# Low-rank embedding, selective state-space scan, FP8-rounded feed-forward layer with residual

A Trainium2 kernel in raw Bass, and a series of changes to it. Each change is traced through the code, then its result is given.

The kernel runs in three stages: `setup_stage` folds the weights, `scan_stage` runs the state-space scan over 16 groups of four sequences, and `ffn_stage` applies a linear layer to rounded activations and adds the scan output. Each stage gives every engine its own instruction stream, and explicit semaphores order the engines. In `ffn_stage` the 64 tiles go through eight turns of `UN = 8`, the first traced with a static index and later ones inside `Fori`, except that ScalarE's last turn is static too. Per tile, ScalarE scales `h2` into `v`, VectorE and GpSimd round it through `e`, `m`, `w` and `q`, TensorE transposes `q` into `qp`, ScalarE copies that to `qt`, TensorE multiplies into `acc`, and VectorE writes `o` for SyncE to store. Most of these buffers have two slots chosen by `j % 2`, while `h2` has eight and `o` has four, and counted waits on semaphores such as `w_ready` and `o_ready` guard production and reuse.

## The inputs

The reference program's inputs, by name, type and shape:

~~~text
x: int32 [64, 128]
L0_tok_lora_down: float32 [8000, 16]
L0_tok_lora_up: float32 [16, 1024]
L0_attn_A_log: float32 [1024, 16]
L0_attn_D: float32 [1024]
L0_attn_x_proj_w: float32 [64, 1024]
L0_attn_dt_proj_w: float32 [1024, 32]
L0_attn_dt_proj_b: float32 [1024]
L0_ffn_weight: float32 [1024, 1024]
L0_ffn_bias: float32 [1024]
~~~

## The kernel

This version passes the check below. Parts that the changes do not touch are left out, as marked.

~~~python
import concourse.bass as bass
from concourse import mybir
from contextlib import ExitStack
FP32 = mybir.dt.float32
BF16 = mybir.dt.bfloat16
I32 = mybir.dt.int32
U32 = mybir.dt.uint32
ALU = mybir.AluOpType
ACT = mybir.ActivationFunctionType
AX = mybir.AxisListType
P = 128
BATCH, SEQ = 64, 128
VOCAB, RANK = 8000, 16
DIM = 1024
STATE = 16
DTR = 32
XP = DTR + 2 * STATE
KT = DIM // P
GB = 4
GROUPS = BATCH // GB
GT = GB * SEQ
HT = KT // 2
HD = HT * P
STACK = 6 * RANK
UNITS = STATE * 2
EPS = 1e-5
FP8_MAX = 448.0
EXP_BITS = 0x7F800000
MIN_NORMAL = 2.0 ** -6
ROUND = 1.5 * 2.0 ** 20
WEIGHT_PARTS = (0, 1, 2, 0, 1, 0)
W_X = 0
W_Z = W_X + DIM
W_H = W_Z + DIM
W_D = W_H + DIM
W_G = W_D + DIM
W_BC = W_G + RANK
W_COLS = W_BC + 2 * STATE
LAG = 3
NDA, NH, NP = 2, 2, 4
F_AT = {6: 0, 9: 1}
PREP_AT = {
    0: {11: [("Z", 0)], 16: [("X", 0)], 17: [("U", 0)], 18: [("Z", 1)], 23: [("X", 1)], 24: [("U", 1)]},
    1: {7: [("E", 0)], 8: [("G", 0)], 12: [("R", 0)], 13: [("C", 0)], 14: [("Z", 0)], 18: [("X", 0)],
        19: [("U", 0)], 20: [("Z", 1)], 24: [("X", 1)], 25: [("U", 1)]},
}
PROLOGUE = [("E", 0), ("G", 0), ("R", 0), ("C", 0), ("Z", 0), ("X", 0), ("U", 0), ("Z", 1), ("X", 1), ("U", 1)]
GATHER_AT, SPLIT_AT, RSTD_AT = 2, 5, 9
Z_AT = {h: {q: u for u, jobs in PREP_AT[h].items() for kind, q in jobs if kind == "Z"} for h in (0, 1)}
ACT_AFTER = 3
def slot_plan(h, final, prep):
    plan = []
    for u in range(UNITS):
        plan.append(("S", u))
        if final and u in F_AT:
            plan.append(("F", F_AT[u]))
        if prep:
            plan += PREP_AT[h].get(u, [])
    return plan
PLAN_FIRST = slot_plan(0, False, True)
PLAN = [slot_plan(0, True, True), slot_plan(1, True, True)]
PLAN_LAST = slot_plan(1, True, False)
N0 = len(PROLOGUE)
NG = len(PLAN[0]) + len(PLAN[1])
assert N0 % 2 == 0 and NG % 2 == 0 and UNITS % NP == 0 and UNITS % NH == 0 and UNITS % NDA == 0
def static(g, value):
    return isinstance(g, int) and g == value
def slot_at(g, h, kind, arg):
    if static(g, 0) and h == 0:
        return 2 + PLAN_FIRST.index((kind, arg))
    if static(g, GROUPS - 1) and h == 1:
        return len(PLAN[0]) + PLAN_LAST.index((kind, arg))
    return (len(PLAN[0]) if h else 0) + PLAN[h].index((kind, arg))
def slot_no(g, h, kind, arg):
    return g * NG + (N0 - 2 + slot_at(g, h, kind, arg))
def slot_side(g, h, kind, arg):
    return slot_at(g, h, kind, arg) % 2
TAIL = slot_no(GROUPS - 1, 1, "S", UNITS - 1) + 1
def setup_stage(nc, d, s):
    with ExitStack() as ctx:
        sb = lambda name, shape, dt: ctx.enter_context(nc.sbuf_tensor(name, shape, dt))
        pb = lambda name, shape, dt: ctx.enter_context(nc.psum_tensor(name, shape, dt))
        sem = lambda name: ctx.enter_context(nc.semaphore(name))
        ids = sb("ids", [P, BATCH], I32)
        idf = sb("idf", [P, 3, BATCH], FP32)
        araw = sb("araw", [P, KT, STATE], FP32)
        drow = sb("drow", [RANK, DIM], FP32)
# ... lines 88 to 99 left out
        p_z = pb("p_z", [P, DIM], FP32)
        ids_in, u_in, a_in, w_in, d_in = (sem(n) for n in ("ids_in", "u_in", "a_in", "w_in", "d_in"))
        ident_ok, zero_ok, uc_ok, uct_done, uct_ok = (sem(n) for n in ("ident_ok", "zero_ok", "uc_ok", "uct_done", "uct_ok"))
        m_done, m_ok, z_done, part_ok, stacked = (sem(n) for n in ("m_done", "m_ok", "z_done", "part_ok", "stacked"))
        a_exp, dve_chain = sem("a_exp"), sem("dve_chain")
        block = ctx.enter_context(nc.Block())
        @block.sync
        def _(sp):
            sp.dma_start(w16[:, W_H:W_H + DIM], d["lora_up"]).then_inc(u_in, 16)
            sp.dma_start(xpw[:, :, :], d["xp_wT"].rearrange("(k p) n -> p k n", p=P)).then_inc(w_in, 16)
            sp.dma_start(dtw[:, :], d["dt_wT"]).then_inc(w_in, 16)
            sp.dma_start(drow[:, :], d["D"].to_broadcast([RANK, DIM])).then_inc(d_in, 16)
            sp.dma_start(s["dtb"][:, :], d["dt_b"]).then_inc(d_in, 16)
            for i in range(3):
                sp.wait_ge(part_ok, i + 1)
                for c, which in enumerate(WEIGHT_PARTS):
                    if which == i:
                        sp.dma_start(s["wst"][c * RANK:(c + 1) * RANK, :], part[:, i, :]).then_inc(stacked, 16)
            sp.wait_ge(stacked, 16 * len(WEIGHT_PARTS))
            sp.wait_ge(d_in, 32)
        @block.gpsimd
        def _(pool):
            nc.gpsimd.memset(s["ident"][:, :], 0.0).then_inc(zero_ok, 1)
            pool.wait_ge(zero_ok, 1)
            nc.gpsimd.affine_select(out=s["ident"][:, :], in_=s["ident"][:, :], compare_op=ALU.not_equal, fill=1.0,
                                    base=0, pattern=[[-1, P]], channel_multiplier=1).then_inc(ident_ok, 1)
        @block.scalar
        def _(act):
            act.dma_start(ids[:, :], d["x"]).then_inc(ids_in, 16)
            act.dma_start(araw[:, :, :], d["A_log"].rearrange("(k p) n -> p k n", p=P)).then_inc(a_in, 16)
            act.wait_ge(a_in, 16)
            nc.scalar.activation(s["aneg"][:, :, :], araw[:, :, :], ACT.Exp).then_inc(a_exp, 1)
        @block.tensor
        def _(pe):
            pe.wait_ge(ident_ok, 1)
            pe.wait_ge(uc_ok, 1)
            for k in range(KT):
                last = nc.tensor.transpose(p_ut[:, k * RANK:(k + 1) * RANK], w16[:, W_X + k * P:W_X + (k + 1) * P],
                                           s["ident"][0:RANK, 0:RANK])
            last.then_inc(uct_done, 1)
            pe.wait_ge(uct_ok, 1)
            pe.wait_ge(w_in, 32)
            for k in range(KT):
                nc.tensor.matmul(p_g[0:RANK, 0:RANK], uct[:, k, :], uct[:, k, :], start=k == 0, stop=k == KT - 1)
            for k in range(KT):
                nc.tensor.matmul(p_bc[0:RANK, 0:2 * STATE], uct[:, k, :], xpw[:, k, DTR:XP], start=k == 0, stop=k == KT - 1)
            for k in range(KT):
                last = nc.tensor.matmul(p_m[0:DTR, 0:RANK], xpw[:, k, 0:DTR], uct[:, k, :], start=k == 0, stop=k == KT - 1)
            last.then_inc(m_done, 1)
            pe.wait_ge(m_ok, 1)
            for j in range(2):
                last = nc.tensor.matmul(p_z[0:RANK, j * 512:(j + 1) * 512], mdt[:, :], dtw[:, j * 512:(j + 1) * 512],
                                        start=True, stop=True)
            last.then_inc(z_done, 1)
        @block.vector
        def _(dve):
            chain = [0]
            def link(ins):
                chain[0] += 1
                ins.then_inc(dve_chain, 1)
                dve.wait_ge(dve_chain, chain[0])
            dve.wait_ge(u_in, 16)
            link(nc.vector.reduce_sum(usum[:, 0:1], w16[:, W_H:W_H + DIM], axis=AX.X))
            link(nc.vector.tensor_scalar(usum[:, 1:2], usum[:, 0:1], -1.0 / DIM, None, ALU.mult))
            nc.vector.tensor_scalar(w16[:, W_X:W_X + DIM], w16[:, W_H:W_H + DIM], usum[:, 1:2], None, ALU.add).then_inc(uc_ok, 1)
            dve.wait_ge(uct_done, 1)
            nc.vector.tensor_copy(uct[:, :, :], p_ut[:, 0:KT * RANK].rearrange("p (k n) -> p k n", k=KT)).then_inc(uct_ok, 1)
            dve.wait_ge(ids_in, 16)
            link(nc.vector.tensor_copy(idf[:, 0, :], ids[:, :]))
            link(nc.vector.tensor_scalar(idf[:, 1, :], idf[:, 0, :], 0.0, float(VOCAB), ALU.is_lt, ALU.mult))
            link(nc.vector.tensor_tensor(idf[:, 2, :], idf[:, 0, :], idf[:, 1, :], ALU.add))
            nc.vector.tensor_scalar(s["idx"][:, :], idf[:, 2, :], 0.0, float(VOCAB - 1), ALU.max, ALU.min)
            dve.wait_ge(a_exp, 1)
            nc.vector.tensor_scalar(s["aneg"][:, :, :], s["aneg"][:, :, :], -1.0, None, ALU.mult)
            dve.wait_ge(d_in, 32)
            nc.vector.tensor_tensor(w16[:, W_D:W_D + DIM], w16[:, W_X:W_X + DIM], drow[:, :], ALU.mult)
            dve.wait_ge(m_done, 1)
            nc.vector.tensor_copy(mdt[:, :], p_m[0:DTR, 0:RANK]).then_inc(m_ok, 1)
            nc.vector.tensor_scalar(w16[:, W_G:W_G + RANK], p_g[0:RANK, 0:RANK], 1.0 / DIM, None, ALU.mult)
            nc.vector.tensor_copy(w16[:, W_BC:W_COLS], p_bc[0:RANK, 0:2 * STATE])
            dve.wait_ge(z_done, 1)
            link(nc.vector.tensor_copy(w16[:, W_Z:W_Z + DIM], p_z[0:RANK, :]))
            nc.vector.tensor_copy(part[:, 0, :], w16[:, :]).then_inc(part_ok, 1)
            dve.wait_ge(part_ok, 1)
            link(nc.vector.tensor_tensor(rest[:, :], w16[:, :], part[:, 0, :], ALU.subtract))
            nc.vector.tensor_copy(part[:, 1, :], rest[:, :]).then_inc(part_ok, 1)
            dve.wait_ge(part_ok, 2)
            nc.vector.tensor_tensor(part[:, 2, :], rest[:, :], part[:, 1, :], ALU.subtract).then_inc(part_ok, 1)
def scan_stage(nc, d, s):
    with ExitStack() as ctx:
        sb = lambda name, shape, dt: ctx.enter_context(nc.sbuf_tensor(name, shape, dt))
        pb = lambda name, shape, dt: ctx.enter_context(nc.psum_tensor(name, shape, dt))
        sem = lambda name: ctx.enter_context(nc.semaphore(name))
# ... lines 193 to 238 left out
        CHAIN = 14
        wraw = [ring[:, :, :, :].rearrange("p a b c -> p (a b c)").rearrange("p (k n) -> p k n", n=DIM)
                for ring in (v, ps)]
        def prep_slot(g, h, kind, arg):
            if isinstance(g, int) and g < 0:
                return PROLOGUE.index((kind, arg)), PROLOGUE.index((kind, arg)) % 2
            return slot_no(g, h, kind, arg), slot_side(g, h, kind, arg)
        def jobs(h, u, last):
            got = PREP_AT[h].get(u, [])
            return [] if last and h == 1 else got
        def z_no(g, h, q):
            return q if isinstance(g, int) and g < 0 else g * 4 + (2 + 2 * h + q)
        def unit_no(g, h, u):
            return g * (2 * UNITS) + (h * UNITS + u)
        def back(g, h, u, n):
            u -= n
            if u < 0:
                u += UNITS
                g, h = (g - 1, 1) if h == 0 else (g, 0)
            if isinstance(g, int) and g < 0:
                return None
            return g, h, u
        def groups(engine, body):
            body(0, False)
            with engine.Fori(1, GROUPS - 1) as g:
                body(g, False)
            body(GROUPS - 1, True)
        @block.sync
        def _(sp):
            def c_job(g, ahead):
                no, _ = prep_slot(g, 1, "C", 0)
                sp.wait_ge(slot_read, no + 1)
                sp.dma_start(d["c"][bass.ds(ahead, 1), :, :].rearrange("o n t -> (o n) t"),
                             ct[:, :]).then_inc(c_stored, 16)
                sp.wait_ge(c_stored, ahead * 16 + 16)
                for c in range(4):
                    if not (isinstance(g, int) and g < 0):
                        sp.wait_ge(p_ready, unit_no(g, 1, 8 * c + 7) + 1)
                    sp.dma_start(cbc[:, 4 * c:4 * c + 4, :],
                                 d["c"][bass.ds(ahead, 1), 4 * c:4 * c + 4, :].rearrange("o n t -> o (n t)")
                                 .to_broadcast([P, 4 * GT])).then_inc(c_loaded[c], 16)
            def h2_job(g, h, gp, hp):
                for bp in range(2):
                    fno = (gp * 2 + hp) * 2 + bp
                    sp.wait_ge(h2o_ready, fno + 1)
                    sp.dma_start(h2v[:, bass.ds(gp * GB + 2 * bp, 2), hp * HD:(hp + 1) * HD],
                                 h2o[:, bp, :, :]).then_inc(h2_stored[bp], 16)
            def body(g, last):
                if not (isinstance(g, int) and g == 0):
                    h2_job(g, 0, g - 1, 1)
                h2_job(g, 1, g, 0)
                if not last:
                    c_job(g, g + 1)
            wv = d["ffn_wT"].rearrange("(a k p) n -> a p k n", p=P, a=2)
            for i in range(2):
                sp.dma_start(wraw[i], wv[i]).then_inc(w_in, 16)
            c_job(-1, 0)
            groups(nc.sync, body)
            h2_job(GROUPS, 0, GROUPS - 1, 1)
            for bp in range(2):
                sp.wait_ge(h2_stored[bp], 16 * 2 * GROUPS)
        @block.gpsimd
        def _(pool):
            def ids_job(ahead):
                nc.gpsimd.tensor_copy(idcur[:, :], s["idx"][:, bass.ds(ahead * GB, GB)]).then_inc(pool_chain, 1)
            def gather_job():
                for b in range(GB):
                    nc.gpsimd.indirect_dma_start(
                        out=eraw[:, b, :], out_offset=None, in_=d["lora_down"],
                        in_offset=bass.IndirectOffsetOnAxis(ap=idcur[:, b:b + 1], axis=0)).then_inc(gathered, 16)
            def split(src, i, ahead, c):
                at = ahead * CHAIN + c
# ... lines 311 to 321 left out
            def split_job(ahead):
                pool.wait_ge(gathered, ahead * (16 * GB) + 16 * GB)
                split(eraw[:, :, :], 0, ahead, 1)
# ... lines 325 to 343 left out
            def cmul(g, h, u):
                n, q = u // 2, u % 2
                sno = slot_no(g, h, "S", u)
                if n % 4 == 0 and q == 0 and h == 0:
                    pool.wait_ge(c_loaded[n // 4], g * 16 + 16)
                pool.wait_ge(slot_read, sno + 1)
                b = back(g, h, u, NP)
                if b:
                    pool.wait_ge(r_done, unit_no(*b) + 1)
                nc.gpsimd.tensor_tensor(ps[:, u % NP, :, :], hs[:, u % NH, :].rearrange("p (j t) -> p j t", j=2),
                                        cbc[:, n:n + 1, :].to_broadcast([P, 2, GT]), ALU.mult).then_inc(p_ready, 1)
            def body(g, last):
                for h in range(2):
                    for u in range(UNITS):
                        if h == 1 and u == GATHER_AT and not last:
                            pool.wait_ge(pool_chain, g * CHAIN + (CHAIN + 1))
                        cmul(g, h, u)
                        if last and h == 1:
                            continue
                        if h == 1 and u == GATHER_AT - 1:
                            ids_job(g + 1)
                        if h == 1 and u == GATHER_AT:
                            gather_job()
                        if h == 1 and u == SPLIT_AT:
                            split_job(g + 1)
                        if h == 1 and u == RSTD_AT:
                            rstd_job(g + 1)
# ... lines 371 to 381 left out
        @block.scalar
        def _(act):
            def softplus_job(g, h, q):
                z = z_no(g, h, q)
                act.wait_ge(z_ready, z + 1)
                nc.scalar.activation(ez[:, :, :], ez[:, :, :], ACT.Exp).then_inc(e_ready, 1)
                act.wait_ge(e_ready, z + 1)
                nc.scalar.activation(ez[:, :, :], ez[:, :, :], ACT.Ln, bias=1.0).then_inc(sp_ready, 1)
            def b_mul(g, h, n):
                b = back(g, h, 2 * n, 4)
                if b:
                    act.wait_ge(slot_full, slot_no(b[0], b[1], "S", b[2] + 1) + 1)
                for i in range(GB):
                    m = nc.scalar.activation(v[:, n % 2, i, :], ut[:, h, i, :], ACT.Copy, scale=bcur[:, i, n:n + 1])
                m.then_inc(v_ready, 1)
            def exp_a(g, h, u):
                n, q = u // 2, u % 2
                b = back(g, h, u, NDA)
                if b:
                    act.wait_ge(slot_read, slot_no(b[0], b[1], "S", b[2]) + 1)
                for j in range(2):
                    t = 2 * q + j
                    m = nc.scalar.activation(
                        da[:, u % NDA, j, :].rearrange("p (b t) -> p b t", b=GB)[:, :, 1:SEQ],
                        dtt[:, h, t, :].rearrange("p (b t) -> p b t", b=GB)[:, :, 1:SEQ],
                        ACT.Exp, scale=s["aneg"][:, h * HT + t, n:n + 1])
                m.then_inc(da_ready, 1)
            def body(g, last):
                for h in range(2):
                    if h == 0:
                        no = slot_no(g - 1, 1, "C", 0) if not isinstance(g, int) or g > 0 else PROLOGUE.index(("C", 0))
                        act.wait_ge(slot_read, no + 1)
                        if not static(g, 0):
                            act.wait_ge(v_ready, g * (2 * STATE))
                        nc.scalar.activation(bcur[:, :, :], bnext[:, :, :], ACT.Copy).then_inc(bcur_ready, 1)
                        act.wait_ge(bcur_ready, g + 1)
                    if h == 1:
                        no = slot_no(g, 0, "U", 1)
                    else:
                        no = slot_no(g - 1, 1, "U", 1) if not isinstance(g, int) or g > 0 else PROLOGUE.index(("U", 1))
                    act.wait_ge(slot_read, no + 1)
                    for u in range(UNITS):
                        if u % 2 == 0:
                            b_mul(g, h, u // 2)
                        exp_a(g, h, u)
                        if last and h == 1:
                            continue
                        for q in range(2):
                            if u == Z_AT[h][q] + ACT_AFTER:
                                softplus_job(g, h, q)
            nc.scalar.preload_act_table_set("natural_log_exp_and_others")
            for q in range(2):
                softplus_job(-1, 1, q)
            act.wait_ge(zero_ok, 1)
            act.wait_ge(wq_ok, KT)
            groups(nc.scalar, body)
        @block.tensor
        def _(pe):
            def free_slot(no):
                if isinstance(no, int) and no < 2:
                    return
                pe.wait_ge(slot_read, no - 1)
# ... lines 444 to 454 left out
            def reduce_n(g, h, u):
                n, q = u // 2, u % 2
                pe.wait_ge(p_ready, unit_no(g, h, u) + 1)
                for j in range(2):
                    m = nc.tensor.matmul(yp[:, 2 * q + j, :], ident[:, :], ps[:, u % NP, j, :],
                                         start=False, stop=n == STATE - 1)
                m.then_inc(r_done, 1)
            def residual(g, h, q):
                if not (isinstance(g, int) and g == 0 and h == 0):
                    pe.wait_ge(y_read, g * 4 + (2 * h + q - 1))
                for j in range(2):
                    c = (h * HT + 2 * q + j) * P
                    nc.tensor.matmul(yp[:, 2 * q + j, :], wst[:, W_H + c:W_H + c + P], et[:, 0, :], start=True, stop=False)
                    nc.tensor.matmul(yp[:, 2 * q + j, :], wst[:, W_D + c:W_D + c + P], et[:, 1, :], start=False, stop=False)
            def h2_trans(no, side, bp, yno):
                free_slot(no)
                pe.wait_ge(y_read, yno)
                for b in range(2):
                    for t in range(HT):
                        m = nc.tensor.transpose(slot[:, side, b * HD + t * P:b * HD + (t + 1) * P],
                                                h2t[:, t, (2 * bp + b) * P:(2 * bp + b + 1) * P], ident[:, :])
                m.then_inc(slot_full, 1)
            def prep(g, h, kind, arg, ahead):
# ... lines 478 to 507 left out
                m.then_inc(slot_full, 1)
            def body(g, last):
                for h in range(2):
                    first = isinstance(g, int) and g == 0 and h == 0
                    for u in range(UNITS):
                        trans(g, h, u)
                        if u in (LAG, LAG + 1):
                            residual(g, h, u - LAG)
                        b = back(g, h, u, LAG)
                        if b:
                            reduce_n(*b)
                        if u in F_AT and not first:
                            bp = F_AT[u]
                            h2_trans(slot_no(g, h, "F", bp), slot_side(g, h, "F", bp), bp, g * 4 + 2 * h)
                        for kind, arg in jobs(h, u, last):
                            prep(g, h, kind, arg, g + 1)
# ... lines 524 to 537 left out
        def _(dve):
# ... lines 539 to 547 left out
            def y_out(g, h, q):
                dve.wait_ge(r_done, unit_no(g, h, UNITS - 2 + q) + 1)
                nc.vector.tensor_copy(h2t[:, 2 * q:2 * q + 2, :], yp[:, 2 * q:2 * q + 2, :]).then_inc(y_read, 1)
# ... lines 551 to 560 left out
            def h2_stats(no, bp, g, h):
                tile = g * GB + 2 * bp
                dve.wait_ge(slot_read, no + 1)
                for b in range(2):
                    nc.vector.bn_stats(s["stats"][:, bass.ds(tile + b, 1), h, :].rearrange("p o f -> p (o f)"), h2o[:, bp, b, :])
                nc.vector.tensor_reduce(s["hmin"][:, bass.ds(tile, 2), h], h2o[:, bp, :, :], AX.X, ALU.min).then_inc(h2o_ready, 1)
            def prep(g, h, kind, arg, ahead):
                no, side = prep_slot(g, h, kind, arg)
# ... lines 569 to 608 left out
                m.then_inc(slot_read, 1)
            def body(g, last):
                for h in range(2):
                    first = isinstance(g, int) and g == 0 and h == 0
                    gp, hp = (g - 1, 1) if h == 0 else (g, 0)
                    for u in range(UNITS):
                        scan(g, h, u)
                        if not first and u in (LAG - 2, LAG - 1):
                            y_out(gp, hp, u - (LAG - 2))
                        if u in F_AT and not first:
                            bp = F_AT[u]
                            h2_out(slot_no(g, h, "F", bp), slot_side(g, h, "F", bp), bp, gp, hp)
                        if u - 1 in F_AT and not first:
                            bp = F_AT[u - 1]
                            h2_stats(slot_no(g, h, "F", bp), bp, gp, hp)
                        for kind, arg in jobs(h, u, last):
                            prep(g, h, kind, arg, g + 1)
            nc.vector.tensor_copy(identb[:, :], ident[:, :])
            nc.vector.memset(ones[:, :], 1.0).then_inc(ones_ok, 1)
            for c in range(NDA):
                z0 = nc.vector.memset(da[:, c, :, :].rearrange("p j (b t) -> p (j b) t", t=SEQ)[:, :, 0:1], 0.0)
            z0.then_inc(zero_ok, 1)
            chain = [0]
            def link(ins):
                chain[0] += 1
                ins.then_inc(dve_chain, 1)
                dve.wait_ge(dve_chain, chain[0])
# ... lines 636 to 644 left out
            def round_weight(k):
                wk = wraw[k // 4][:, k % 4, :]
                link(nc.vector.tensor_scalar(wk, wk, wabs[:, 3:4], None, ALU.mult))
                link(nc.vector.tensor_scalar(wexp[:, :].bitcast(I32), wk.bitcast(I32), EXP_BITS, None, ALU.bitwise_and))
                link(nc.vector.tensor_scalar(wexp[:, :], wexp[:, :], MIN_NORMAL, ROUND, ALU.max, ALU.mult))
                link(nc.vector.tensor_tensor(wk, wk, wexp[:, :], ALU.add))
                nc.vector.tensor_tensor(s["wq"][:, k, :], wk, wexp[:, :], ALU.subtract).then_inc(wq_ok, 1)
                dve.wait_ge(wq_ok, k + 1)
            for i, (kind, arg) in enumerate(PROLOGUE):
                prep(-1, 1, kind, arg, 0)
                if i < KT:
                    round_weight(i)
            groups(nc.vector, body)
            for q in range(2):
                y_out(GROUPS - 1, 1, q)
            for bp in range(2):
                h2_out(TAIL + bp, bp, bp, GROUPS - 1, 1)
                h2_stats(TAIL + bp, bp, GROUPS - 1, 1)
def ffn_stage(nc, d, s):
    with ExitStack() as ctx:
        sb = lambda name, shape, dt: ctx.enter_context(nc.sbuf_tensor(name, shape, dt))
        pb = lambda name, shape, dt: ctx.enter_context(nc.psum_tensor(name, shape, dt))
        sem = lambda name: ctx.enter_context(nc.semaphore(name))
        UN = 8
        OP = 4
        TURNS = BATCH // UN
        ms = sb("ms", [P, 4, BATCH], FP32)
        dev = sb("dev", [P, BATCH, 4], FP32)
        mean = sb("mean", [P, BATCH], FP32)
        std = sb("std", [P, BATCH], FP32)
        rstd = sb("rstd", [P, BATCH], FP32)
        ext = sb("ext", [P, 2, BATCH], FP32)
        sc = sb("sc", [P, BATCH], FP32)
        nb = sb("nb", [P, BATCH], FP32)
        cm = sb("cm", [P, 4], FP32)
        row = sb("row2", [1, P], FP32)
        ones = sb("ones2", [1, P], FP32)
        identb = sb("identb", [P, P], BF16)
        wq = s["wq"]
        brow = sb("brow", [1, 2, DIM], FP32)
        bpart = sb("bpart", [1, 3, DIM], BF16)
        bst = sb("bst", [3, DIM], BF16)
        ones3 = sb("ones3", [3, P], BF16)
        h2 = sb("h2_in", [P, UN, DIM], FP32)
        v = sb("v2", [P, 2, DIM], FP32)
        e = sb("e2", [P, DIM], FP32)
        m = sb("m2", [P, 2, DIM], FP32)
        w = sb("w2", [P, 2, DIM], FP32)
        q = sb("q2", [P, 2, DIM], BF16)
        qt = sb("qt", [P, 2, KT, P], BF16)
        o = sb("o", [P, OP, DIM], FP32)
        p_m = pb("p_m", [P, 512], FP32)
        qp = pb("qp", [P, 2, KT * P], BF16)
        acc = pb("acc", [P, 2, DIM], FP32)
        names = ("identb_ok bias_in var_ok std_ok cm_ok row_done max_ok bc_done ones_ok scale_ok dve_chain h2_used "
                 "v_ready hb_ready q_ready qp_ready qt_ready acc_ready o_ready").split()
        (identb_ok, bias_in, var_ok, std_ok, cm_ok, row_done, max_ok, bc_done, ones_ok, scale_ok, dve_chain, _,
         v_ready, hb_ready, q_ready, qp_ready, qt_ready, acc_ready, o_ready) = (sem("f_" + n) for n in names)
        h2_in = [sem(f"f_h2_in{j}") for j in range(UN)]
        o_out = [sem(f"f_o_out{j}") for j in range(OP)]
        e_done = sem("f_e_done")
        m_ready, w_ready, bpart_ok, bst_in, ones3_ok = (sem("f_" + n) for n in ("m_ready", "w_ready", "bpart_ok", "bst_in", "ones3_ok"))
        block = ctx.enter_context(nc.Block())
        h2v = d["h2"].rearrange("(b p) c -> p b c", p=P)
        ov = d["out"].rearrange("(b p) c -> p b c", p=P)
        def turns(engine, body):
            body(0)
            with engine.Fori(1, TURNS) as i:
                body(i)
        @block.sync
        def _(sp):
            sp.dma_start(brow[:, 0, :], d["ffn_b"]).then_inc(bias_in, 16)
            sp.wait_ge(bpart_ok, 1)
            for i in range(3):
                sp.dma_start(bst[i:i + 1, :], bpart[:, i, :]).then_inc(bst_in, 16)
            def body(i):
                for j in range(UN):
                    sp.wait_ge(o_ready, i * UN + (j + 1))
                    sp.dma_start(ov[:, bass.ds(i * UN + j, 1), :].rearrange("p o c -> p (o c)"), o[:, j % OP, :]).then_inc(o_out[j % OP], 16)
            turns(nc.sync, body)
            for j in range(OP):
                sp.wait_ge(o_out[j], 16 * (BATCH // OP))
        @block.gpsimd
        def _(pool):
            def body(i):
                for j in range(UN):
                    pool.wait_ge(m_ready, i * UN + (j + 1))
                    if not (static(i, 0) and j < 2):
                        pool.wait_ge(q_ready, i * UN + (j - 1))
                    nc.gpsimd.tensor_tensor(w[:, j % 2, :], v[:, j % 2, :], m[:, j % 2, :], ALU.add).then_inc(w_ready, 1)
            turns(nc.gpsimd, body)
        @block.scalar
        def _(act):
            def load(i, j):
                act.dma_start(h2[:, j, :], h2v[:, bass.ds(i * UN + j, 1), :].rearrange("p o c -> p (o c)")).then_inc(h2_in[j], 16)
            for j in range(4):
                load(0, j)
            act.wait_ge(var_ok, 1)
            nc.scalar.activation(std[:, :], ms[:, 1, :], ACT.Sqrt).then_inc(std_ok, 1)
            act.wait_ge(scale_ok, 1)
            def qt_copy(i, j):
                act.wait_ge(qp_ready, i * UN + (j + 1))
                if not (static(i, 0) and j < 2):
                    act.wait_ge(acc_ready, i * UN + (j - 1))
                nc.scalar.activation(qt[:, j % 2, :, :], qp[:, j % 2, :].rearrange("p (k t) -> p k t", k=KT),
                                     ACT.Copy).then_inc(qt_ready, 1)
            def body(i, last=False):
                for j in range(UN):
                    act.wait_ge(h2_in[j], i * 16 + 16)
                    if not (static(i, 0) and j < 2):
                        act.wait_ge(w_ready, i * UN + (j - 1))
                    nc.scalar.activation(v[:, j % 2, :], h2[:, j, :], ACT.Identity, bias=nb[:, bass.ds(i * UN + j, 1)],
                                         scale=sc[:, bass.ds(i * UN + j, 1)]).then_inc(v_ready, 1)
                    if not (static(i, 0) and j < 2):
                        qt_copy(*((i, j - 2) if j >= 2 else (i - 1, j + UN - 2)))
                    if not (static(i, 0) and j < 4):
                        act.wait_ge(o_ready, i * UN + (j - 3))
                    if j < 4:
                        load(i, j + 4)
                    elif not last:
                        load(i + 1, j - 4)
            def first_and_last(body):
                body(0)
                with nc.scalar.Fori(1, TURNS - 1) as i:
                    body(i)
                body(TURNS - 1, True)
            first_and_last(body)
            qt_copy(TURNS - 1, UN - 2)
            qt_copy(TURNS - 1, UN - 1)
        @block.tensor
        def _(pe):
            pe.wait_ge(cm_ok, 1)
            nc.tensor.transpose(p_m[0:1, 0:P], cm[:, 0:1], s["ident"][:, :]).then_inc(row_done, 1)
            pe.wait_ge(ones_ok, 1)
            pe.wait_ge(max_ok, 1)
            nc.tensor.matmul(p_m[:, P:P + 1], ones[0:1, :], row[0:1, 0:1], start=True, stop=True).then_inc(bc_done, 1)
            pe.wait_ge(identb_ok, 1)
            def transposes(i, j):
                pe.wait_ge(q_ready, i * UN + (j + 1))
                if not (static(i, 0) and j < 2):
                    pe.wait_ge(qt_ready, i * UN + (j - 1))
                for k in range(KT):
                    t = nc.tensor.transpose(qp[:, j % 2, k * P:(k + 1) * P], q[:, j % 2, k * P:(k + 1) * P], identb[:, :])
                t.then_inc(qp_ready, 1)
            def products(i, j):
                pe.wait_ge(qt_ready, i * UN + (j + 1))
                if not (static(i, 0) and j < 2):
                    pe.wait_ge(o_ready, i * UN + (j - 1))
                for n in range(2):
                    for k in range(KT):
                        nc.tensor.matmul(acc[:, j % 2, n * HD:(n + 1) * HD], qt[:, j % 2, k, :],
                                         wq[:, k, n * HD:(n + 1) * HD], start=k == 0, stop=False)
                    if static(i, 0) and j == 0 and n == 0:
                        pe.wait_ge(bst_in, 48)
                        pe.wait_ge(ones3_ok, 1)
                    t = nc.tensor.matmul(acc[:, j % 2, n * HD:(n + 1) * HD], ones3[:, :], bst[:, n * HD:(n + 1) * HD],
                                         start=False, stop=True)
                t.then_inc(acc_ready, 1)
            def body(i):
                for j in range(UN):
                    transposes(i, j)
                    if not (static(i, 0) and j == 0):
                        products(*((i, j - 1) if j else (i - 1, UN - 1)))
            turns(nc.tensor, body)
            products(TURNS - 1, UN - 1)
        @block.vector
        def _(dve):
            chain = [0]
            def link(ins):
                chain[0] += 1
                ins.then_inc(dve_chain, 1)
                dve.wait_ge(dve_chain, chain[0])
            part = s["stats"][:, :, :, :].rearrange("p b h (a c) -> p b (h a) c", c=3)
            link(nc.vector.reduce_sum(ms[:, 0, :], part[:, :, :, 1], axis=AX.X))
            link(nc.vector.tensor_scalar(mean[:, :], ms[:, 0, :], 0.25, None, ALU.mult))
            link(nc.vector.tensor_tensor(dev[:, :, :], part[:, :, :, 1],
                                         mean[:, :].unsqueeze(2).to_broadcast([P, BATCH, 4]), ALU.subtract))
            link(nc.vector.tensor_tensor(dev[:, :, :], dev[:, :, :], dev[:, :, :], ALU.mult))
            link(nc.vector.scalar_tensor_tensor(dev[:, :, :], dev[:, :, :], DIM / 4.0, part[:, :, :, 2], ALU.mult, ALU.add))
            link(nc.vector.reduce_sum(ms[:, 0, :], dev[:, :, :], axis=AX.X))
            nc.vector.tensor_scalar(ms[:, 1, :], ms[:, 0, :], 1.0 / DIM, EPS, ALU.mult, ALU.add).then_inc(var_ok, 1)
            dve.wait_ge(std_ok, 1)
            link(nc.vector.reciprocal(rstd[:, :], std[:, :]))
            link(nc.vector.tensor_tensor(ext[:, 0, :], s["hmax"][:, :, 0], s["hmax"][:, :, 1], ALU.max))
# ... lines 829 to 832 left out
            link(nc.vector.tensor_tensor(ext[:, 0, :], ext[:, 0, :], rstd[:, :], ALU.mult))
            nc.vector.reduce_max(cm[:, 0:1], ext[:, 0, :], axis=AX.X).then_inc(cm_ok, 1)
            nc.vector.memset(ones[:, :], 1.0).then_inc(ones_ok, 1)
            nc.vector.tensor_copy(identb[:, :], s["ident"][:, :]).then_inc(identb_ok, 1)
            dve.wait_ge(row_done, 1)
            nc.vector.reduce_max(row[0:1, 0:1], p_m[0:1, 0:P], axis=AX.X).then_inc(max_ok, 1)
            dve.wait_ge(bc_done, 1)
            link(nc.vector.tensor_scalar(cm[:, 1:2], p_m[:, P:P + 1], 1e-12, 1.0 / FP8_MAX, ALU.max, ALU.mult))
            link(nc.vector.reciprocal(cm[:, 2:3], cm[:, 1:2]))
            link(nc.vector.tensor_tensor(cm[:, 3:4], cm[:, 1:2], s["winv"][:, :], ALU.mult))
            link(nc.vector.tensor_scalar(sc[:, :], rstd[:, :], cm[:, 2:3], None, ALU.mult))
            nc.vector.scalar_tensor_tensor(nb[:, :], mean[:, :], -1.0, sc[:, :], ALU.mult, ALU.mult).then_inc(scale_ok, 1)
            nc.vector.memset(ones3[:, :], 1.0).then_inc(ones3_ok, 1)
            link(nc.vector.reciprocal(cm[:, 2:3], cm[:, 3:4]))
            dve.wait_ge(bias_in, 16)
            link(nc.vector.tensor_scalar(brow[:, 0, :], brow[:, 0, :], cm[0:1, 2:3], None, ALU.mult))
            link(nc.vector.tensor_copy(bpart[:, 0, :], brow[:, 0, :]))
            link(nc.vector.tensor_tensor(brow[:, 1, :], brow[:, 0, :], bpart[:, 0, :], ALU.subtract))
            link(nc.vector.tensor_copy(bpart[:, 1, :], brow[:, 1, :]))
            nc.vector.tensor_tensor(bpart[:, 2, :], brow[:, 1, :], bpart[:, 1, :], ALU.subtract).then_inc(bpart_ok, 1)
            def exponent(i, j):
                dve.wait_ge(v_ready, i * UN + (j + 1))
                if not (static(i, 0) and j == 0):
                    dve.wait_ge(m_ready, i * UN + j)
                nc.vector.tensor_scalar(e[:, :].bitcast(I32), v[:, j % 2, :].bitcast(I32), EXP_BITS, None,
                                        ALU.bitwise_and).then_inc(e_done, 1)
            def constant(i, j):
                dve.wait_ge(e_done, i * UN + (j + 1))
                nc.vector.tensor_scalar(m[:, j % 2, :], e[:, :], MIN_NORMAL, ROUND, ALU.max, ALU.mult).then_inc(m_ready, 1)
            def rounded(i, j):
                dve.wait_ge(w_ready, i * UN + (j + 1))
                if not (static(i, 0) and j < 2):
                    dve.wait_ge(qp_ready, i * UN + (j - 1))
                nc.vector.tensor_tensor(q[:, j % 2, :], w[:, j % 2, :], m[:, j % 2, :], ALU.subtract).then_inc(q_ready, 1)
            def output(i, j):
                dve.wait_ge(acc_ready, i * UN + (j + 1))
                if not (static(i, 0) and j < OP):
                    dve.wait_ge(o_out[j % OP], i * (16 * UN // OP) + 16 * (j // OP))
                nc.vector.scalar_tensor_tensor(o[:, j % OP, :], acc[:, j % 2, :], cm[:, 3:4], h2[:, j, :],
                                               ALU.mult, ALU.add).then_inc(o_ready, 1)
            def body(i):
                for j in range(UN):
                    exponent(i, j)
                    if not (static(i, 0) and j < 1):
                        gi, gj = (i, j - 1) if j >= 1 else (i - 1, UN - 1)
                        rounded(gi, gj)
                    constant(i, j)
                    if not (static(i, 0) and j < 3):
                        gi, gj = (i, j - 3) if j >= 3 else (i - 1, j + UN - 3)
                        output(gi, gj)
            turns(nc.vector, body)
            rounded(TURNS - 1, UN - 1)
            output(TURNS - 1, UN - 3)
            output(TURNS - 1, UN - 2)
            output(TURNS - 1, UN - 1)
def build(nc, d):
    d["h2"] = nc.dram_tensor("h2_scratch", (BATCH * SEQ, DIM), FP32, kind="Internal").ap()
    d["c"] = nc.dram_tensor("c_scratch", (GROUPS, STATE, GT), FP32, kind="Internal").ap()
    with ExitStack() as ctx:
        s = {}
        for name, shape, dt in (
                ("ident", [P, P], FP32),
                ("winv", [P, 1], FP32),
                ("stats", [P, BATCH, 2, 6], FP32),
                ("hmax", [P, BATCH, 2], FP32),
                ("hmin", [P, BATCH, 2], FP32),
                ("idx", [P, BATCH], U32),
                ("wst", [STACK, W_COLS], BF16),
                ("wq", [P, KT, DIM], BF16),
                ("dtb", [P, KT], FP32),
                ("aneg", [P, KT, STATE], FP32)):
            s[name] = ctx.enter_context(nc.sbuf_tensor("s_" + name, shape, dt))
# ... lines 905 to 907 left out
def kernel(x, L0_tok_lora_down, L0_tok_lora_up, L0_attn_A_log, L0_attn_D, L0_attn_x_proj_w, L0_attn_dt_proj_w,
# ... lines 909 to 923 left out
    }
    nc = bacc.Bacc("TRN2", target_bir_lowering=False, num_devices=1)
    d, feeds = {}, {}
    for name, a in arrays.items():
        feeds["in_" + name] = a
        d[name] = nc.dram_tensor("in_" + name, a.shape, mybir.dt.from_np(a.dtype), kind="ExternalInput").ap()
    out = nc.dram_tensor("out_h", (BATCH * SEQ, DIM), FP32, kind="ExternalOutput")
    d["out"] = out.ap()
    build(nc, d)
    r = run_bass_kernel_spmd(nc, [feeds], core_ids=[0])
    return r.results[0]["out_h"].reshape(BATCH, SEQ, DIM)
~~~

## The check

Each version is built for the chip and then run in the instruction-level simulator with its race detector on. The run must end, and the outputs must be finite and agree with the reference within bounds. A version can fail by a data race (a PSUM bank conflict among them), a semaphore race, a deadlock, NaN or inf, wrong values, a read of memory that it has not written, or a refusal by the build. The simulator fills memory that was never written with NaN and refuses most reads of bytes that still belong to an earlier tile.

## Change 1, to the kernel above

~~~diff
--- before.py
+++ after.py
@@ -874,11 +874,11 @@
                 for j in range(UN):
                     exponent(i, j)
                     if not (static(i, 0) and j < 1):
-                        gi, gj = (i, j - 1) if j >= 1 else (i - 1, UN - 1)
+                        gi, gj = (i, j - 1) if j >= 1 else (i - 1, j + 3)
                         rounded(gi, gj)
                     constant(i, j)
                     if not (static(i, 0) and j < 3):
-                        gi, gj = (i, j - 3) if j >= 3 else (i - 1, j + UN - 3)
+                        gi, gj = (i, j - 3) if j >= 3 else (i - 1, j + 1)
                         output(gi, gj)
             turns(nc.vector, body)
             rounded(TURNS - 1, UN - 1)
~~~

In the VectorE body of `ffn_stage`, the tile taken from the previous turn becomes `j + 3` instead of `UN - 1` for `rounded`, and `j + 1` instead of `j + UN - 3` for `output`. Two things are to be checked: whether the `h2` slot that `output` reads belongs to the same tile as its `acc` slot, and whether the `w_ready` count in `rounded` covers the `w` tile it reads.

For `j` of 0, 1 and 2 in turn `i`, `output` now names tiles 1, 2 and 3 of turn `i - 1`. The other branch lags by three, so tiles 5, 6 and 7 are the ones still to be output. `acc[:, j % 2, :]` gives slots 1, 0 and 1 for either set, but `h2[:, j, :]` gives slots 1, 2 and 3, which ScalarE's `load(i + 1, j - 4)` has already aimed at the next turn. The `h2` row and the `acc` product belong to different tiles, which is a second fault.

`rounded` stands earlier in `body`. At `j = 0` of turn 1 it is `rounded(0, 3)`: it awaits `w_ready` of 4 and reads `w[:, 1, :]`. GpSimd's add for tile 7, the eighth `w_ready` increment, also writes that slot.

`rounded(0, 6)`, earlier on VectorE, awaited `w_ready` of 7. The latest other ordering path is `exponent(1, 0)`, which awaits `v_ready` of 9. ScalarE issues that ninth activation after `w_ready` of 7. Seven adds are therefore ordered before the read, and nothing orders the eighth. The read of `w` slot 1 races with it.

Verdict: it fails with a data race.

Result: the version failed with a data race.

~~~text
RaceCondition: Single-core race (core 0)
READ(w2) without proper synchronization with prior op WRITE(w2) which is Pool instruction #1363, but this READ is only synchronized with Pool instructions through #1362.
Prior Instruction I-7703 :  PL TensorTensor wait:S[f_q_ready]>=6 out=[dt.float32@w2_set+1024:[[2048, 128], [1, 1024]]] in=[dt.float32@v2_set+1024:[[2048, 128], [1, 1024]], dt.float32@m2_set+1024:[[2048, 128], [1, 1024]]] op=AluOpType.add  update:S[f_w_ready]++1
Current Instruction I-8749 : DVE TensorTensor wait:S[f_qp_ready]>=R[DVE_tmp_8746] out=[dt.bfloat16@q2_set+1024:[[2048, 128], [1, 1024]]] in=[dt.float32@w2_set+1024:[[2048, 128], [1, 1024]], dt.float32@m2_set+1024:[[2048, 128], [1, 1024]]] op=AluOpType.subtract  update:S[f_q_ready]++1
~~~

## Change 2, to the kernel above

~~~diff
--- before.py
+++ after.py
@@ -665,8 +665,7 @@
         sb = lambda name, shape, dt: ctx.enter_context(nc.sbuf_tensor(name, shape, dt))
         pb = lambda name, shape, dt: ctx.enter_context(nc.psum_tensor(name, shape, dt))
         sem = lambda name: ctx.enter_context(nc.semaphore(name))
-        UN = 8
-        OP = 4
+        UN = 4
         TURNS = BATCH // UN
         ms = sb("ms", [P, 4, BATCH], FP32)
         dev = sb("dev", [P, BATCH, 4], FP32)
@@ -692,7 +691,7 @@
         w = sb("w2", [P, 2, DIM], FP32)
         q = sb("q2", [P, 2, DIM], BF16)
         qt = sb("qt", [P, 2, KT, P], BF16)
-        o = sb("o", [P, OP, DIM], FP32)
+        o = sb("o", [P, 4, DIM], FP32)
         p_m = pb("p_m", [P, 512], FP32)
         qp = pb("qp", [P, 2, KT * P], BF16)
         acc = pb("acc", [P, 2, DIM], FP32)
@@ -701,7 +700,7 @@
         (identb_ok, bias_in, var_ok, std_ok, cm_ok, row_done, max_ok, bc_done, ones_ok, scale_ok, dve_chain, _,
          v_ready, hb_ready, q_ready, qp_ready, qt_ready, acc_ready, o_ready) = (sem("f_" + n) for n in names)
         h2_in = [sem(f"f_h2_in{j}") for j in range(UN)]
-        o_out = [sem(f"f_o_out{j}") for j in range(OP)]
+        o_out = [sem(f"f_o_out{j}") for j in range(UN)]
         e_done = sem("f_e_done")
         m_ready, w_ready, bpart_ok, bst_in, ones3_ok = (sem("f_" + n) for n in ("m_ready", "w_ready", "bpart_ok", "bst_in", "ones3_ok"))
         block = ctx.enter_context(nc.Block())
@@ -720,10 +719,10 @@
             def body(i):
                 for j in range(UN):
                     sp.wait_ge(o_ready, i * UN + (j + 1))
-                    sp.dma_start(ov[:, bass.ds(i * UN + j, 1), :].rearrange("p o c -> p (o c)"), o[:, j % OP, :]).then_inc(o_out[j % OP], 16)
+                    sp.dma_start(ov[:, bass.ds(i * UN + j, 1), :].rearrange("p o c -> p (o c)"), o[:, j, :]).then_inc(o_out[j], 16)
             turns(nc.sync, body)
-            for j in range(OP):
-                sp.wait_ge(o_out[j], 16 * (BATCH // OP))
+            for j in range(UN):
+                sp.wait_ge(o_out[j], 16 * TURNS)
         @block.gpsimd
         def _(pool):
             def body(i):
@@ -737,7 +736,7 @@
         def _(act):
             def load(i, j):
                 act.dma_start(h2[:, j, :], h2v[:, bass.ds(i * UN + j, 1), :].rearrange("p o c -> p (o c)")).then_inc(h2_in[j], 16)
-            for j in range(4):
+            for j in range(UN):
                 load(0, j)
             act.wait_ge(var_ok, 1)
             nc.scalar.activation(std[:, :], ms[:, 1, :], ACT.Sqrt).then_inc(std_ok, 1)
@@ -756,13 +755,13 @@
                     nc.scalar.activation(v[:, j % 2, :], h2[:, j, :], ACT.Identity, bias=nb[:, bass.ds(i * UN + j, 1)],
                                          scale=sc[:, bass.ds(i * UN + j, 1)]).then_inc(v_ready, 1)
                     if not (static(i, 0) and j < 2):
-                        qt_copy(*((i, j - 2) if j >= 2 else (i - 1, j + UN - 2)))
-                    if not (static(i, 0) and j < 4):
-                        act.wait_ge(o_ready, i * UN + (j - 3))
-                    if j < 4:
-                        load(i, j + 4)
-                    elif not last:
-                        load(i + 1, j - 4)
+                        qt_copy(i, j - 2)
+                    if j == 0 and not static(i, 0):
+                        act.wait_ge(o_ready, i * UN)
+                        load(i, UN - 1)
+                    if j > 0 and not last:
+                        act.wait_ge(o_ready, i * UN + j)
+                        load(i + 1, j - 1)
             def first_and_last(body):
                 body(0)
                 with nc.scalar.Fori(1, TURNS - 1) as i:
@@ -804,7 +803,7 @@
                 for j in range(UN):
                     transposes(i, j)
                     if not (static(i, 0) and j == 0):
-                        products(*((i, j - 1) if j else (i - 1, UN - 1)))
+                        products(i, j - 1)
             turns(nc.tensor, body)
             products(TURNS - 1, UN - 1)
         @block.vector
@@ -864,21 +863,21 @@
                 if not (static(i, 0) and j < 2):
                     dve.wait_ge(qp_ready, i * UN + (j - 1))
                 nc.vector.tensor_tensor(q[:, j % 2, :], w[:, j % 2, :], m[:, j % 2, :], ALU.subtract).then_inc(q_ready, 1)
-            def output(i, j):
+            def output(i, j, first=False):
                 dve.wait_ge(acc_ready, i * UN + (j + 1))
-                if not (static(i, 0) and j < OP):
-                    dve.wait_ge(o_out[j % OP], i * (16 * UN // OP) + 16 * (j // OP))
-                nc.vector.scalar_tensor_tensor(o[:, j % OP, :], acc[:, j % 2, :], cm[:, 3:4], h2[:, j, :],
+                if not static(i, 0):
+                    dve.wait_ge(o_out[j], i * 16)
+                nc.vector.scalar_tensor_tensor(o[:, j, :], acc[:, j % 2, :], cm[:, 3:4], h2[:, j, :],
                                                ALU.mult, ALU.add).then_inc(o_ready, 1)
             def body(i):
                 for j in range(UN):
                     exponent(i, j)
                     if not (static(i, 0) and j < 1):
-                        gi, gj = (i, j - 1) if j >= 1 else (i - 1, UN - 1)
+                        gi, gj = (i, j - 1) if j >= 1 else (i - 1, j + 3)
                         rounded(gi, gj)
                     constant(i, j)
                     if not (static(i, 0) and j < 3):
-                        gi, gj = (i, j - 3) if j >= 3 else (i - 1, j + UN - 3)
+                        gi, gj = (i, j - 3) if j >= 3 else (i - 1, j + 1)
                         output(gi, gj)
             turns(nc.vector, body)
             rounded(TURNS - 1, UN - 1)
~~~

The feed-forward stage goes to turns of four tiles with `OP` removed, and the `h2` loads, `o_out` waits and previous-turn indices are rewritten to match. Two things are to be checked: whether each `o_ready` count awaited before `load` is reachable without a `v_ready` that ScalarE issues only later, and whether `qt_copy` and `products` called with negative `j` keep the previous turn's slots and counts.

In turn 0 ScalarE issues the `v` activation for `j = 0`, then the one for `j = 1`, so `v_ready` reaches 2. It then meets `act.wait_ge(o_ready, i * UN + j)` with a count of 1. The only instruction that raises `o_ready` is in VectorE's `output`, and `output(0, 0)` is called at `j = 3`.

Before that call VectorE meets `exponent(0, 2)`, which awaits `v_ready` of 3. ScalarE issues that third activation behind its own wait. `output(0, 0)` also needs `acc_ready` of 1, hence `qt_copy(0, 0)`, which ScalarE issues at `j = 2`. The others stop too: GpSimd at `m_ready` of 3, TensorE at `q_ready` of 2, SyncE at `o_ready` of 1. The circle from ScalarE through VectorE back to ScalarE is closed.

The negative indices hold. `qt_copy(i, -2)` awaits `qp_ready` of `4i - 1` and uses slot 0, as tile 2 of the previous turn does. `products(i, -1)` awaits `qt_ready` of `4i` and uses slot 1. The machine stops in turn 0, before either call is reached.

Verdict: it deadlocks.

Result: the version deadlocked.

~~~text
DeadlockException: Deadlock detected!
simulate(): machine quiescent with 37 timeline(s) still parked — deadlock:
  core 0 I-7588: parked on SemWait { wait: SyncWait { sync_type: semaphore, id: 170, ant_name: Some("f_o_ready"), wait_mode: sem_ge_imm, wait_value: Some(1), wait_reg: None }, receive_overhead_ns: 0 }
  core 0 I-7647: parked on SemWait { wait: SyncWait { sync_type: semaphore, id: 180, ant_name: Some("f_m_ready"), wait_mode: sem_ge_imm, wait_value: Some(3), wait_reg: None }, receive_overhead_ns: 8 }
  core 0 I-7697: parked on SemWait { wait: SyncWait { sync_type: semaphore, id: 170, ant_name: Some("f_o_ready"), wait_mode: sem_ge_imm, wait_value: Some(1), wait_reg: None }, receive_overhead_ns: 4 }
[cut]
~~~

## Change 3, to the kernel above

~~~diff
--- before.py
+++ after.py
@@ -804,7 +804,7 @@
                 for j in range(UN):
                     transposes(i, j)
                     if not (static(i, 0) and j == 0):
-                        products(*((i, j - 1) if j else (i - 1, UN - 1)))
+                        products(i, j - 1)
             turns(nc.tensor, body)
             products(TURNS - 1, UN - 1)
         @block.vector
~~~

The TensorE body of the feed-forward stage calls `products(i, j - 1)` for every `j`, so the previous turn's last tile is named `(i, -1)` instead of `(i - 1, UN - 1)`. Two things are to be checked: whether the `qt_ready` and `o_ready` counts at `j = -1` equal those of that tile, and whether `j % 2` selects its `qt` and `acc` slots.

The call at `j = 0` is made only where `static(i, 0)` is false, so `i` there is the `Fori` index from 1 to 7. `products(i, -1)` awaits `qt_ready` at `i * UN + (j + 1)`, which is `8i`; tile 7 of turn `i - 1` has `8(i - 1) + 8`, the same number. The `o_ready` wait is `i * UN + (j - 1)`, or `8i - 2`, against `8(i - 1) + 6`. With `i` at least 1 the count is 6 or more, so it is never negative. The guard `static(i, 0) and j < 2` is false for a loop index, so this wait is emitted. Both counts are those of that tile.

Python's `-1 % 2` is 1, and `7 % 2` is 1, so `qt[:, j % 2, k, :]` and `acc[:, j % 2, ...]` use slot 1 as tile 7 requires. `wq`, `ones3` and `bst` are indexed without `j`. The `bst_in` and `ones3_ok` waits belong to `static(i, 0) and j == 0`, which `body(0)` reaches through `products(0, 0)` at `j = 1`. For `j` from 1 to 7 the old expression also gave `(i, j - 1)`. Each turn multiplies the right tile in the right slots.

Verdict: it passes the check.

Result: the version passed the check.
